# A change to a kernel

A Trainium2 kernel in raw Bass. Each change is traced through the code before it is run; then its result is given, and at the end why.

## The inputs

From the reference program:

~~~python
kernel_name = 'mk_decoder_preln_d1_seqx_r4_9d57a5'
~~~

The reference program's inputs, by name, type and shape:

~~~text
x: float32 [8, 256, 1024]
ctx_4096: float32 [8, 256, 1024]
L0_attn_Win: float32 [128, 1024]
L0_attn_bin: float32 [128]
L0_attn_ln1_w: float32 [4, 128]
L0_attn_ln1_b: float32 [4, 128]
L0_attn_phz_re: float32 [4, 128]
L0_attn_phz_im: float32 [4, 128]
L0_attn_lc_re: float32 [4, 128]
L0_attn_lc_im: float32 [4, 128]
L0_attn_sc_lin: float32 [4, 128]
L0_attn_ln2_w: float32 [4, 128]
L0_attn_ln2_b: float32 [4, 128]
L0_attn_W1: float32 [4, 512, 128]
L0_attn_b1: float32 [4, 512]
L0_attn_W2: float32 [4, 128, 512]
L0_attn_b2: float32 [4, 128]
L0_attn_lnl_w: float32 [128]
L0_attn_lnl_b: float32 [128]
L0_attn_Wout: float32 [1024, 128]
L0_attn_bout: float32 [1024]
L0_xattn_conv_w: float32 [1, 2, 7]
L0_xattn_bn_gamma: float32 [1]
L0_xattn_bn_beta: float32 [1]
L0_ffn_gate_w: float32 [1024, 8]
L0_ffn_expert_w: float32 [8, 1024, 1024]
~~~

## The kernel

This version passes the check below. Parts that the changes do not touch are left out, as marked.

~~~python
from contextlib import ExitStack
import concourse.bass as bass
from concourse import mybir
F32 = mybir.dt.float32
I32 = mybir.dt.int32
U32 = mybir.dt.uint32
BF16 = mybir.dt.bfloat16
ALU = mybir.AluOpType
ACT = mybir.ActivationFunctionType
AX = mybir.AxisListType
ds = bass.ds
P = 128
BANK = 512
EPS = 1e-5
FLT_MAX = 3.4028234663852886e38
# ... lines 16 to 19 left out
def decoder_kernel(nc, x, ctx_map, w_in, b_in, ln1_w, ln1_b, phz_re, phz_im, lc_re, lc_im, sc_lin, ln2_w, ln2_b,
                   w1, b1, w2, b2, lnl_w, lnl_b, w_out, b_out, conv_w, bn_gamma, bn_beta, gate_w, expert_w, out):
    B, S, D = x.shape
# ... lines 23 to 26 left out
    N = B * S
    NT = N // P
    KD = D // P
    FT = FF // P
    CW = BANK
    CH = N // CW
    TPC = CW // P
    BPC = CW // S
    CT = S // P
    KC = crucial_count(S)
    KS = S - KC
# ... lines 38 to 47 left out
    with ctx:
        def sb(name, shape, dt=F32):
            return ctx.enter_context(nc.sbuf_tensor(name, shape, dt))
        def sem(name):
            return ctx.enter_context(nc.semaphore(name))
        X = sb("X", [P, NT, D])
        Xf = X[:, :, :].rearrange("p t d -> p (t d)")
        T = sb("T", [P, KD, N])
        Tf = T[:, :, :].rearrange("p k n -> p (k n)")
        M = sb("M", [P, KD, N], mybir.dt.bfloat16)
        H = sb("H", [P, N])
        nat = sb("nat", [P, TPC, D])
        natf = nat[:, :, :].rearrange("p u d -> p (u d)")
        fin = sb("fin", [P, 2, CW])
# ... lines 62 to 69 left out
        late = sb("late", [P, 2 * D])
        wout_t, bout_b = late[:, 0:D], late[:, D:2 * D]
# ... lines 72 to 88 left out
        cos_t = in_t(NL * S).rearrange("p (l s) -> p l s", l=NL)
        sin_t = in_t(NL * S).rearrange("p (l s) -> p l s", l=NL)
# ... lines 91 to 101 left out
        tab = in_t(4 * NL * S // 2).rearrange("p (k l s) -> p k l s", k=4, l=NL)
# ... lines 103 to 126 left out
        with nc.Block() as block:
# ... lines 128 to 203 left out
            def _(dve):
                v = nc.vector
                n_link = [0]
                def link(ins):
                    n_link[0] += 1
                    ins.then_inc(set_dve, 1)
# ... lines 210 to 238 left out
                link(v.tensor_tensor(layer_par[:, :, UR0], t_re, t_im, ALU.subtract))
# ... lines 240 to 255 left out
        def hold(eng, done, n):
            eng.wait_ge(done, n)
            eng.sem_inc(held, 1)
# ... lines 259 to 262 left out
        def row_of(q, u):
            return X[:, ds(q * TPC + u, 1), :].rearrange("p a d -> p (a d)")
        def load_row(sp, q, u):
            sp.dma_start(row_of(q, u), x2d[ds(q * CW + u * P, P), :]).then_inc(r_in[u], 16)
# ... lines 267 to 274 left out
        def ln_stats(dve, src, u, n):
            v = nc.vector
            v.bn_stats(st6[:, u, 0:6], src[:, 0:BANK])
            v.bn_stats(st6[:, u, 6:12], src[:, BANK:D]).then_inc(ln_stat, 1)
# ... lines 279 to 285 left out
        def ln_apply(dve, dst, src, u, n):
            dve.wait_ge(ln_rstd, n)
            nc.vector.tensor_scalar(dst, src, mv[:, u, 0:1], rs[:, u, 0:1], ALU.subtract, ALU.mult).then_inc(ln_out, 1)
        def products(pe, q, u):
            for n in range(2):
                pe.wait_ge(x1_done, q * 8 + 2 * u + n + 5)
                cols = slice(n * BANK, (n + 1) * BANK)
                nc.tensor.matmul(bank[2 + 2 * (u % 2) + n][:, :], yn[:, q * CW + u * P:q * CW + (u + 1) * P],
                                 wout_t[:, cols], start=True, stop=False)
                pe.wait_ge(r_bias, q * TPC + u + 1)
                nc.tensor.matmul(bank[2 + 2 * (u % 2) + n][:, :], ident[:, :], X[:, q * TPC + u, cols],
# ... lines 297 to 308 left out
        xn_t = X[:, :, :].rearrange("p t d -> p (t d)").rearrange("p (k n) -> p k n", k=KD)
        with nc.Block() as block:
            @block.sync
            def _(sp):
                with sp.Fori(0, CH) as q:
                    for u in range(TPC):
                        sp.wait_ge(emb_tp, q * 8 + 2 * u + 2)
                        sp.dma_start(nat[:, u, :], x2d[ds(q * CW + u * P, P), :]).then_inc(x_in[u], 16)
            @block.gpsimd
            def _(pool):
# ... lines 319 to 326 left out
                def angles(m):
# ... lines 328 to 333 left out
                    step(cos_t[:, :, m:2 * m], tab[:, 0, :, 0:m], tab[:, 1, :, 0:m], ALU.subtract)
                def doubled(m):
# ... lines 336 to 339 left out
                    step(c_m, t_c, t_s, ALU.subtract)
# ... lines 341 to 344 left out
                assert S == 1 << (NT // 2)
# ... lines 346 to 349 left out
            def _(dve):
                v = nc.vector
                with dve.Fori(0, CH) as q:
# ... lines 353 to 359 left out
                def link(ins):
                    n_link[0] += 1
                    ins.then_inc(tab_dve, 1)
# ... lines 363 to 376 left out
            def _(pe):
                pe.sem_inc(emb_tp, 8)
                with pe.Fori(0, CH) as q:
# ... lines 380 to 389 left out
                    for k in range(KD):
                        mm = nc.tensor.matmul(bank[4][:, :], win_t[:, k, :], xn_t[:, k, ds(q * CW, CW)], start=(k == 0), stop=(k == KD - 1))
                    mm.then_inc(emb_mm, 1)
            @block.scalar
            def _(act):
                act.sem_inc(emb_tpev, 4)
                act.sem_inc(emb_ev, 1)
                with act.Fori(0, CH) as q:
                    for u in range(TPC):
                        for h in range(2):
                            act.wait_ge(emb_tp, q * 8 + 2 * u + h + 9)
                            nc.scalar.copy(xn_t[:, 4 * h:4 * h + 4, ds(q * CW + u * P, P)],
                                           bank[2 * (u % 2) + h][:, :].rearrange("p (k n) -> p k n", k=4)).then_inc(emb_tpev, 1)
                    act.wait_ge(emb_mm, q + 1)
                    nc.scalar.activation(H[:, ds(q * CW, CW)], bank[4][:, :], ACT.Identity, bias=block_par[:, 0:1]).then_inc(emb_ev, 1)
# ... lines 405 to 409 left out
        WK = WINDOW + S
        LOW, HIGH = -0.5, 0.0
        AIM = KS - WINDOW / 2 + 0.5
        AIM_S = 2 * AIM - S
# ... lines 414 to 418 left out
        under = Tf[:, GT * WK:GT * WK + GT * S // 2].bitcast(BF16).rearrange("p (i s) -> p i s", i=GT)
        so = GT * WK + GT * S // 2
# ... lines 421 to 444 left out
        hid = Xf[:, 0:2 * FT * CW].rearrange("p (q t n) -> p q t n", q=2, t=FT)
# ... lines 446 to 456 left out
        def chunk(buf, q):
            return buf[:, q * CW:(q + 1) * CW]
        def by_seq(buf, q):
            return chunk(buf, q).rearrange("p (b s) -> p b s", b=BPC)
# ... lines 461 to 468 left out
        with nc.Block() as block:
            @block.sync
            def _(sp):
                sp.sem_inc(w1_tp, 1)
                sp.sem_inc(w2_tp, 1)
                sp.sem_inc(ctx_tp, 8)
                sp.sem_inc(x1_done, 8)
                with sp.Fori(0, NL) as l:
# ... lines 477 to 488 left out
            def _(pool):
                g = nc.gpsimd
                def power(q, n, ve_done, done):
                    pool.wait_ge(ve_done, n)
                    g.tensor_tensor(rs[:, q, :], ve[:, q, :], neg_half[:, 0:TPC], ALU.pow).then_inc(done, 1)
# ... lines 494 to 496 left out
                def chained(g_, n, done):
                    pool.wait_ge(sel_pool, g_ * CHAIN + n + 1)
                    pool.sem_inc(done, 1)
# ... lines 500 to 509 left out
                def third_threshold(g_):
                    pool.wait_ge(s0_sum, g_ * (2 * GT) + 2 * GT)
                    for n, how in enumerate((
                            (rise, s_hi, s_lo, ALU.subtract),
# ... lines 514 to 517 left out
                            (miss, c_aim, s_lo, ALU.subtract),
# ... lines 519 to 523 left out
                def last_threshold(g_):
# ... lines 525 to 528 left out
                    for n, how in enumerate((
                            (rise, rise, side, ALU.mult),
                            (rise, rise, s_lo, ALU.add),
                            (rise, rise, s_1, ALU.subtract),
                            (width, width, side, ALU.mult),
                            (width, width, t_lo, ALU.add),
                            (width, width, t_1, ALU.subtract),
# ... lines 536 to 540 left out
                            (miss, c_aim, s_1, ALU.subtract),
# ... lines 542 to 545 left out
                def layer(l):
                    sin_l = sin_t[:, ds(l, 1), :].to_broadcast([P, BPC, S])
# ... lines 548 to 553 left out
                    if not isinstance(l, int):
# ... lines 555 to 563 left out
                for dst, val in ((c_low, LOW), (c_width, HIGH - LOW), (c_one, 1.0), (c_aim, AIM_S), (c_inv, -1.0)):
                    ins = g.memset(dst, val)
                ins.then_inc(sel_pool, 1)
# ... lines 567 to 569 left out
                with pool.Fori(1, NL) as l:
# ... lines 571 to 575 left out
            def _(pe):
# ... lines 577 to 590 left out
                with pe.Fori(0, NL) as l:
# ... lines 592 to 621 left out
                    def fill(n):
# ... lines 623 to 627 left out
                        for k in (2 * j, 2 * j + 1):
                            for h in range(CT):
                                mm = nc.tensor.transpose(bank[HD[j % 2]][:, (k % 2) * S + h * P:(k % 2) * S + (h + 1) * P],
# ... lines 631 to 686 left out
            def _(act):
                a = nc.scalar
                def square(q, done):
                    a.activation(chunk(sq, q), chunk(H, q), ACT.Square).then_inc(done, 1)
                act.sem_inc(hid_act, 2)
                act.sem_inc(ctx_set, 2)
                for q in range(CH):
                    square(q, sq1)
                def masks(g):
                    hold(act, round_rep, (g + 1) * (QUICK * GT) + GT)
                    for u in range(2):
                        a.activation(M[:, :, ds((g * 2 + u) * S, S)], w[:, u * KD:(u + 1) * KD, WINDOW:WK][:, :, ::-1], ACT.Relu,
                                     scale=1e-30, bias=ones[:, 0:1]).then_inc(mask_done, 1)
                def layer(l):
# ... lines 701 to 718 left out
                    def count_signs(thr, sums, done, i):
                        u, k = divmod(i, KD)
                        a.activation(M[:, k, ds((l * 2 + u) * S, S)], cT[:, ds((l % 2) * 2 + u, 1), k, :].rearrange("p a s -> p (a s)"), ACT.Sign,
                                     scale=-1.0, bias=thr[:, i:i + 1], accum_out=sums[:, i:i + 1]).then_inc(done, 1)
                    def search(q):
                        if q == 0 and not isinstance(l, int):
# ... lines 725 to 751 left out
                with act.Fori(2, NL) as l:
# ... lines 753 to 758 left out
            def _(dve):
# ... lines 760 to 762 left out
                def stats(g, first):
                    for i in range(first, first + 4):
# ... lines 765 to 779 left out
                def without_under(g):
                    hold(dve, mask_done, g * 2 + 2)
                    for u in range(2):
                        hold(dve, counted, g * GT + (u + 1) * KD + 1)
                        v.scalar_tensor_tensor(w[:, u * KD:(u + 1) * KD, WINDOW:WK], under[:, u * KD:(u + 1) * KD, :], -FLT_MAX,
                                               cT[:, ds((g % 2) * 2 + u, 1), :, :].rearrange("p a k s -> p (a k) s"), ALU.mult, ALU.subtract).then_inc(w_set, 1)
                def fill_pads(g):
# ... lines 787 to 791 left out
                    v.tensor_scalar(pad_neg, pad01, -1.0, FLT_MAX, ALU.add, ALU.mult).then_inc(sel_small, 1)
# ... lines 793 to 795 left out
                    v.scalar_tensor_tensor(pad01, pad01, FLT_MAX, pad_neg, ALU.mult, ALU.add).then_inc(sel_small, 1)
                    hold(dve, sel_small, g * 6 + 4)
                    v.tensor_reduce(off_max[:, ds(g, 1)], off[:, :], AX.X, ALU.max).then_inc(sel_small, 1)
                    hold(dve, sel_small, g * 6 + 5)
                    hold(dve, w_set, g * 2 + 6)
                def take(n_before, pads, part, tiles=range(GT)):
                    for i in tiles:
# ... lines 803 to 806 left out
                        else:
                            v.match_replace(w[:, i, pads:], top8[:, i, :], w[:, i, pads:], -FLT_MAX).then_inc(round_rep, 1)
                def plus_eps(q, n, var_done, done):
                    dve.wait_ge(var_done, n)
                    v.tensor_scalar(ve[:, q, :], bank[VAR[q % 2]][:, 0:TPC], EPS, None, ALU.add).then_inc(done, 1)
                def scale(q, n, bc_done, done):
                    dve.wait_ge(bc_done, n)
                    v.tensor_tensor(chunk(yn, q), chunk(H, q), bank[BC[q % 2]][:, :], ALU.mult).then_inc(done, 1)
                dve.sem_inc(counted, 1)
                dve.sem_inc(mask_done, 2)
                dve.sem_inc(round_rep, GT)
                dve.sem_inc(w_set, 4)
                dve.sem_inc(t0_set, 1)
# ... lines 820 to 823 left out
                def layer(l):
                    back = not isinstance(l, int) or l > 0
                    rounds = not isinstance(l, int)
                    base = l * CH
                    cos_l = cos_t[:, ds(l, 1), :].to_broadcast([P, BPC, S])
# ... lines 829 to 834 left out
                    rho = cur[:, RHO:RHO + 1].to_broadcast([P, S])
# ... lines 836 to 838 left out
                    def scan(q):
                        dve.wait_ge(a_in, base + q + 1)
                        dve.wait_ge(b_in, base + q + 1)
                        for b in range(BPC):
                            for buf, first in ((a_buf, UR0), (b_buf, UI0)):
                                part = buf[:, q * CW + b * S:q * CW + (b + 1) * S]
                                sc = v.tensor_tensor_scan(part, rho, part, cur[:, first:first + 1], ALU.mult, ALU.add)
# ... lines 846 to 921 left out
                with dve.Fori(2, NL) as l:
                    layer(l)
                g = NG - 1
                take(((g - 1) * QUICK + 1) * GT, 0, 0, range(8, 16))
                take(((g - 1) * QUICK + 1) * GT, 0, 1)
                for u in range(2):
                    counts(g, u)
                without_under(g)
                fill_pads(g)
                for r in range(QUICK):
                    for part in range(2):
                        take((g * QUICK + r) * GT, 0, part)
                hold(dve, sel_small, NG * 6)
                v.tensor_reduce(off_one, off_max, AX.X, ALU.max).then_inc(sel_small, 1)
                hold(dve, sel_small, NG * 6 + 1)
                v.tensor_scalar(off_any, off_one, float((WINDOW // 2) ** 2), None, ALU.is_gt).then_inc(off_set, 1)
                hold(dve, off_mm, 1)
                v.tensor_copy(off_i[:, :], bank[0][:, 0:1]).then_inc(sel_small, 1)
        free = TPC * D
        cin_all = Xf[:, free:free + CT * D].rearrange("p (h l) -> p h l", h=CT)
        WA = S + PADS
        w_all = Xf[:, free + CT * D:free + CT * D + KD * WA].rearrange("p (i s) -> p i s", i=KD)
        assert free + CT * D + KD * WA <= 3 * free
        top_all = Xf[:, 3 * free:3 * free + KD * 8].rearrange("p (i s) -> p i s", i=KD)
        all_in, all_tp, all_w, all_max, all_rep, all_mask = (sem(n) for n in ("all_in", "all_tp", "all_w", "all_max", "all_rep", "all_mask"))
        with nc.Block() as block:
            @block.sync
            def _(sp):
                missed = sp.value_load(off_i[0:1, 0:1], min_val=0, max_val=P)
                with sp.If(missed > 0):
                    sp.sem_inc(all_tp, 1)
                    with sp.Fori(0, B) as b:
                        sp.wait_ge(all_tp, b + 1)
                        sp.dma_start(cin_all, ctx_map[ds(b, 1), :, :].rearrange("a (h p) l -> p (a h) l", p=P)).then_inc(all_in, 16)
            @block.tensor
            def _(pe):
                missed = pe.value_load(off_i[0:1, 0:1], min_val=0, max_val=P)
                with pe.If(missed > 0):
                    with pe.Fori(0, B) as b:
                        pe.wait_ge(all_in, b * 16 + 16)
                        pe.wait_ge(all_w, b * 5 + 1)
                        for k in range(KD):
                            for h in range(CT):
                                mm = nc.tensor.transpose(bank[k // 2][:, (k % 2) * S + h * P:(k % 2) * S + (h + 1) * P],
                                                         cin_all[:, h, k * P:(k + 1) * P], ident[:, :])
                        mm.then_inc(all_tp, 1)
            @block.vector
            def _(dve):
                v = nc.vector
                missed = dve.value_load(off_i[0:1, 0:1], min_val=0, max_val=P)
                with dve.If(missed > 0):
                    dve.sem_inc(all_w, 1)
                    dve.sem_inc(all_mask, 1)
                    dve.sem_inc(all_rep, KD)
                    with dve.Fori(0, B) as b:
                        hold(dve, all_mask, b + 1)
                        v.memset(w_all[:, :, 0:PADS], FLT_MAX).then_inc(all_w, 1)
                        hold(dve, all_tp, b + 2)
                        for j in range(4):
                            v.tensor_scalar(w_all[:, 2 * j:2 * j + 2, PADS:WA], bank[j][:, :].rearrange("p (k s) -> p k s", k=2)[:, :, ::-1],
                                            -1.0, None, ALU.mult).then_inc(all_w, 1)
                        hold(dve, all_w, b * 5 + 6)
                        with dve.Fori(0, ROUNDS) as r:
                            n = (b * ROUNDS + r) * KD
                            for i in range(KD):
                                hold(dve, all_rep, n + i + 1)
                                v.max(top_all[:, i, :], w_all[:, i, :]).then_inc(all_max, 1)
                            for i in range(KD):
                                hold(dve, all_max, n + i + 1)
                                v.match_replace(w_all[:, i, :], top_all[:, i, :], w_all[:, i, :], -FLT_MAX).then_inc(all_rep, 1)
                        hold(dve, all_rep, b * (ROUNDS * KD) + (ROUNDS + 1) * KD)
                        v.tensor_scalar(M[:, :, ds(b * S, S)], w_all[:, :, PADS:WA][:, :, ::-1], -FLT_MAX, None, ALU.is_gt).then_inc(all_mask, 1)
        UN = TPC
        KU = KD // 2
        ring = [nat[:, 2 + u, :] for u in range(2)]
        crux = [H[:, u * KU * S:(u + 1) * KU * S].rearrange("p (k s) -> p k s", k=KU) for u in range(2)]
        rest = fin[:, :, :].rearrange("p a n -> p (a n)").rearrange("p (k s) -> p k s", k=KU)
        pooled = ewide[:, 0:4 * KD * B].rearrange("p (m i k b) -> p m i k b", m=2, i=2, k=KD)
        logits = sb("logits", [P, NT, E])
        assert E == KD
        totals = logits[:, :, :].rearrange("p t e -> p (t e)").rearrange("p (k t) -> p k t", k=KD)
# ... lines 1003 to 1013 stand in the diff
                with sp.Fori(1, CH) as q:
                    for u in range(TPC):
                        sp.wait_ge(x1_done, q * 8 + 2 * u + 2)
# ... lines 1017 to 1039 stand in the diff
                def sums(q, j):
                    hold(act, cr_mul, q * UN + j + 1)
                    hold(act, cr_sum, q * UN + j + 2)
                    for k in range(KU):
                        ins = a.activation(junk[k], crux[j % 2][:, k, :], ACT.Copy,
                                           accum_out=pooled[:, 1, 0, (j % 2) * KU + k, ds(q * BPC + j // 2, 1)])
                    ins.then_inc(cr_sum, 1)
                def tiles(q, pools):
                    for u in range(TPC):
                        if pools:
                            sums(q - 1, u)
                        for h in range(2):
                            act.wait_ge(x1_tp, q * 8 + 2 * u + h + 5)
                            for j in range(4):
                                ins = a.activation(T[:, 4 * h + j, ds(q * CW + u * P, P)], bank[6 + h][:, j * P:(j + 1) * P], ACT.Copy,
                                                   accum_out=totals[:, 4 * h + j, ds(q * TPC + u, 1)])
                            ins.then_inc(x1_tpev, 1)
                        if not isinstance(q, int) or q < CH - 1 or u < 2:
                            rows(act, q + (u + 2) // TPC, (u + 2) % TPC)
                act.sem_inc(x1_tpev, 2)
                act.sem_inc(cr_sum, 2)
                tiles(0, False)
                with act.Fori(1, CH - 1) as q:
                    tiles(q, True)
                tiles(CH - 1, True)
                for j in range(UN):
                    sums(CH - 1, j)
            @block.tensor
            def _(pe):
                def turned(q, u):
                    pe.wait_ge(ln_out, q * TPC + u + NT + 1)
                    for h in range(2):
                        pe.wait_ge(x1_tpev, q * 8 + 2 * u + h + 1)
                        for j in range(4):
                            k = 4 * h + j
                            mm = nc.tensor.transpose(bank[6 + h][:, j * P:(j + 1) * P], ring[u % 2][:, k * P:(k + 1) * P], ident[:, :])
                        mm.then_inc(x1_tp, 1)
                for t in range(NT + 2):
                    if 2 <= t < NT:
                        products(pe, *divmod(t, TPC))
                    if t >= 2:
                        turned(*divmod(t - 2, TPC))
# ... lines 1082 to 1105 stand in the diff
                        if u == 0 and late:
                            maxima(q - 2, UN - 1)
                        if u > 0 and pools:
                            crucial(q - 1, u)
                        hold(dve, x1_done, q * 8 + 2 * u + 10)
                        ln_stats(dve, row_of(q, u), u, q * TPC + u + NT + 1)
                        if pools:
                            if u == 0:
                                crucial(q - 1, u)
# ... lines 1115 to 1125 stand in the diff
                crucial(CH - 1, 0)
                for j in range(UN):
                    if j + 1 < UN:
                        crucial(CH - 1, j + 1)
                    maxima(CH - 1, j)
# ... lines 1131 to 1136 stand in the diff
                v.tensor_tensor(avg[1], avg[1], avg[0], ALU.subtract).then_inc(av_set, 1)
                dve.wait_ge(av_set, 2)
                for i, n in enumerate((KC, KS)):
                    v.tensor_scalar(avg[i], avg[i], 1.0 / n, None, ALU.mult).then_inc(av_set, 1)
        lo = 0
        def in_late(*shape):
            nonlocal lo
            n = 1
            for s in shape:
                n *= s
            lo += n
            flat = late[:, lo - n:lo]
            names = "abcd"[:len(shape)]
            return flat.rearrange(f"p ({' '.join(names)}) -> p {' '.join(names)}", **dict(zip(names, shape)))
        z = in_late(2, KD * B)
        zz = in_late(2, KD * B)
        gsum = in_late(2)
        gmean = in_late(2)
        gvar = in_late(2)
        grs = in_late(2)
        g_dve, g_pe, g_pool, g_act = (sem(n) for n in ("g_dve", "g_pe", "g_pool", "g_act"))
        CNT = D * B
        with nc.Block() as block:
            @block.tensor
            def _(pe):
                pin = pooled[:, :, :, :, :].rearrange("p m i k b -> p m i (k b)")
                zb = bank[0][:, 0:2 * KD * B].rearrange("p (i n) -> p i n", i=2)
                edge = B
                for c in range(2):
                    nc.tensor.matmul(zb[:, :, :], band[:, c, P:2 * P], pin[:, c, :, :], start=(c == 0), stop=False, skip_group_check=True)
                for c in range(2):
                    for i in range(2):
                        nc.tensor.matmul(zb[:, i, edge:], band[:, c, 2 * P:3 * P], pin[:, c, i, 0:KD * B - edge], start=False, stop=False, skip_group_check=True)
                        mm = nc.tensor.matmul(zb[:, i, 0:KD * B - edge], band[:, c, 0:P], pin[:, c, i, edge:], start=False, stop=(c == 1 and i == 1),
                                              skip_group_check=True)
                mm.then_inc(g_pe, 1)
                pe.wait_ge(g_dve, 2)
                nc.tensor.matmul(bank[1][:, 0:2], ones[:, :], gsum[:, :], start=True, stop=True).then_inc(g_pe, 1)
                pe.wait_ge(g_dve, 6)
                nc.tensor.matmul(bank[2][:, 0:2], ones[:, :], gsum[:, :], start=True, stop=True).then_inc(g_pe, 1)
            @block.gpsimd
            def _(pool):
                pool.wait_ge(g_dve, 7)
                nc.gpsimd.tensor_tensor(grs[:, :], gvar[:, :], neg_half[:, 0:2], ALU.pow).then_inc(g_pool, 1)
            @block.scalar
            def _(act):
                act.wait_ge(g_dve, 10)
                nc.scalar.activation(z[:, :, :], z[:, :, :], ACT.Sigmoid).then_inc(g_act, 1)
            @block.vector
            def _(dve):
                v = nc.vector
                n_link = [0]
                def link(ins):
                    n_link[0] += 1
                    ins.then_inc(g_dve, 1)
                    dve.wait_ge(g_dve, n_link[0])
                dve.wait_ge(g_pe, 1)
                link(v.tensor_copy(z[:, :, :], bank[0][:, 0:2 * KD * B].rearrange("p (i n) -> p i n", i=2)))
                link(v.tensor_reduce(gsum[:, :], z[:, :, :], AX.X, ALU.add))
                dve.wait_ge(g_pe, 2)
                link(v.tensor_scalar(gmean[:, :], bank[1][:, 0:2], 1.0 / CNT, None, ALU.mult))
                link(v.tensor_tensor(z[:, :, :], z[:, :, :], gmean[:, :].unsqueeze(2).to_broadcast([P, 2, KD * B]), ALU.subtract))
                link(v.tensor_tensor(zz[:, :, :], z[:, :, :], z[:, :, :], ALU.mult))
                link(v.tensor_reduce(gsum[:, :], zz[:, :, :], AX.X, ALU.add))
                dve.wait_ge(g_pe, 3)
                link(v.tensor_scalar(gvar[:, :], bank[2][:, 0:2], 1.0 / CNT, EPS, ALU.mult, ALU.add))
                dve.wait_ge(g_pool, 1)
                link(v.tensor_tensor(z[:, :, :], z[:, :, :], grs[:, :].unsqueeze(2).to_broadcast([P, 2, KD * B]), ALU.mult))
                link(v.tensor_scalar(z[:, :, :], z[:, :, :], bn_gb[:, 0:1], bn_gb[:, 1:2], ALU.mult, ALU.add))
                link(v.tensor_scalar(z[:, :, :], z[:, :, :], 0.0, None, ALU.max))
                dve.wait_ge(g_act, 1)
                link(v.tensor_tensor(z[:, 0, :], z[:, 0, :], z[:, 1, :], ALU.subtract))
        gsel = [natf[:, u * N:(u + 1) * N].rearrange("p (k s) -> p k s", k=KD) for u in range(2)]
        nring = [H[:, u * D:(u + 1) * D] for u in range(2)]
        xt = [fin[:, :, :].rearrange("p a n -> p (a n)").rearrange("p (k n) -> p k n", k=KD),
              late[:, D:2 * D].rearrange("p (k n) -> p k n", k=KD)]
        assert lo <= D
        wslot = Tf.rearrange("p (w k n) -> p w k n", w=2, k=KD)
        out_init = sem("out_init")
        w_in_sem = [sem(f"w_in{w}") for w in range(2)]
# ... lines 1217 to 1221 left out
        def peeled(body):
            def run(eng):
                for b in range(2):
                    body(b, b)
                with eng.Fori(1, B // 2 - 1) as i:
# ... lines 1227 to 1231 left out
        with nc.Block() as block:
            @block.sync
            def _(sp):
                with sp.Fori(0, B) as b:
                    for h in range(CT):
                        t = b * CT + h
                        sp.wait_ge(x2_done, t * 2 + 6)
                        sp.dma_start(out[ds(t * P, P), :], X[:, ds(t, 1), :].rearrange("p a d -> p (a d)")).then_inc(out_init, 16)
                        sp.wait_ge(ln_out, t + 2 * NT + 1)
                        sp.dma_start(x_nrm[ds(t * P, P), :], nring[h]).then_inc(nrm_st[h], 16)
                sp.dma_start(out[N:N + P, :], X[:, 0, :]).then_inc(out_init, 16)
# ... lines 1243 to 1246 left out
            def _(pool):
                def gated(b, par, h):
                    hold(pool, gmul, b + 1)
                    part = gsel[par][:, h * KU:(h + 1) * KU, :]
                    nc.gpsimd.tensor_tensor(part, part, T[:, h * KU:(h + 1) * KU, ds(b * S, S)], ALU.mult).then_inc(gm_done, 1)
                def step(b, par):
                    for h in range(2):
                        if not isinstance(b, int) or b < B - 1:
# ... lines 1255 to 1260 left out
            def _(act):
                a = nc.scalar
                def gates_of(b, par):
                    hold(act, back_mm, b * 2 + 2)
                    for k in range(KD):
                        ins = a.activation(gsel[par][:, k, :], M[:, k, ds(b * S, S)], ACT.Identity,
                                           scale=z[:, 0, ds(k * B + b, 1)], bias=z[:, 1, ds(k * B + b, 1)])
                    ins.then_inc(gmul, 1)
# ... lines 1269 to 1274 left out
                def step(b, par):
                    if not isinstance(b, int) or b > 0:
                        copies(b - 1, 0)
                    if not isinstance(b, int) or b < B - 2:
                        gates_of(b + 2, par)
                    if not isinstance(b, int) or b > 0:
                        copies(b - 1, 1)
                act.sem_inc(back_mm, 4)
                act.sem_inc(l_tpev, 2)
# ... lines 1284 to 1289 left out
            def _(pe):
# ... lines 1291 to 1312 left out
                def step(b, par):
                    back(b, par)
                    if not isinstance(b, int) or b > 0:
                        forth(b - 1, 0)
                        if not isinstance(b, int) or b > 1:
# ... lines 1318 to 1320 left out
                pe.sem_inc(l_mm, 2)
# ... lines 1322 to 1328 left out
            def _(dve):
                v = nc.vector
                def row_at(t):
                    return X[:, ds(t, 1), :].rearrange("p a d -> p (a d)")
# ... lines 1333 to 1345 left out
                def step(b, par):
                    residual(b, par, 0)
                    if not isinstance(b, int) or b > 0:
# ... lines 1349 to 1351 left out
                for u in range(2):
                    dve.sem_inc(nrm_st[u], 16)
                dve.sem_inc(l_tp, 4)
                dve.sem_inc(x2_done, 4)
# ... lines 1356 to 1359 left out
        Mf = M[:, :, :].rearrange("p k n -> p (k n)").bitcast(F32)
# ... lines 1361 to 1374 left out
        first = small(NT)
# ... lines 1376 to 1407 left out
        with nc.Block() as block:
# ... lines 1409 to 1424 left out
            def _(dve):
                v = nc.vector
                n_link = [0]
                def link(ins):
                    n_link[0] += 1
                    ins.then_inc(r_dve, 1)
# ... lines 1431 to 1433 left out
                link(v.tensor_reduce(best[:, 0, :], logits[:, :, :], AX.X, ALU.max))
                link(v.tensor_tensor(eq[:, :, :], logits[:, :, :], over_e(best[:, 0, :]), ALU.is_equal))
                link(v.tensor_tensor(eq[:, :, :], eq[:, :, :], rev_e[:, :, :], ALU.mult))
                link(v.tensor_reduce(first[:, :], eq[:, :, :], AX.X, ALU.max))
                link(v.tensor_tensor(hot[:, 0, :, :], eq[:, :, :], over_e(first[:, :]), ALU.is_equal))
                link(v.scalar_tensor_tensor(masked[:, :, :], hot[:, 0, :, :], -FLT_MAX, logits[:, :, :], ALU.mult, ALU.add))
                link(v.tensor_reduce(best[:, 1, :], masked[:, :, :], AX.X, ALU.max))
                link(v.tensor_tensor(eq[:, :, :], masked[:, :, :], over_e(best[:, 1, :]), ALU.is_equal))
                link(v.tensor_tensor(eq[:, :, :], eq[:, :, :], rev_e[:, :, :], ALU.mult))
                link(v.tensor_reduce(first[:, :], eq[:, :, :], AX.X, ALU.max))
                link(v.tensor_tensor(hot[:, 1, :, :], eq[:, :, :], over_e(first[:, :]), ALU.is_equal))
                link(v.tensor_tensor(either[:, :, :], hot[:, 0, :, :], hot[:, 1, :, :], ALU.add))
                assert n_link[0] == 12
                link(v.tensor_tensor(e2[:, :], best[:, 1, :], best[:, 0, :], ALU.subtract))
# ... lines 1448 to 1456 left out
                link(v.tensor_reduce(need[:, :], full[:, :, :], AX.X, ALU.add))
                link(v.tensor_tensor_scan(end[:, :], ones[:, 0:E], need[:, :], 0.0, ALU.mult, ALU.add))
                link(v.tensor_tensor(begin[:, :], end[:, :], need[:, :], ALU.subtract))
                link(v.tensor_tensor(upto[:, :, :], upto[:, :, :], tot[:, :, :], ALU.subtract))
# ... lines 1461 to 1463 left out
                for k in range(2):
                    link(v.tensor_tensor(eq[:, :, :], hot[:, k, :, :], place[:, :, :], ALU.mult))
                    link(v.tensor_reduce(pos[:, k, :], eq[:, :, :], AX.X, ALU.add))
# ... lines 1467 to 1473 left out
                link(v.tensor_reduce(who[:, :], past[:, :, :].rearrange("p e s -> p s e"), AX.X, ALU.add))
# ... lines 1475 to 1479 left out
                for k in range(2):
# ... lines 1481 to 1486 left out
                    dve.sem_inc(hot_set, 1)
# ... lines 1488 to 1506 left out
        with nc.Block() as block:
            @block.sync
            def _(sp):
                for w in range(2):
                    sp.wait_ge(w_in_sem[w], 16)
                    sp.sem_inc(w_ready, 1)
                with sp.Fori(0, E // 2 - 1) as i:
# ... lines 1514 to 1517 left out
                    for w in range(2):
                        sp.wait_ge(w_in_sem[w], i * 16 + 32)
                        sp.sem_inc(w_ready, 1)
            @block.gpsimd
            def _(pool):
# ... lines 1523 to 1528 left out
                def scatter(j, u, first=False):
                    pool.wait_ge(y_act, j + IN_FLIGHT + 1)
                    pool.wait_ge(y_dve, j + IN_FLIGHT + 1)
                    if not first:
                        pool.wait_ge(y_out, j * 16)
                    pool.sem_inc(held, 1)
# ... lines 1535 to 1541 left out
                for u in range(IN_FLIGHT):
                    gather(IN_FLIGHT + u, u)
                    scatter(u, u, first=u == 0)
                with pool.Fori(2, ITER) as i:
# ... lines 1546 to 1559 left out
            def _(pe):
# ... lines 1561 to 1582 left out
                pe.sem_inc(xg_tp, 6)
                pe.sem_inc(tile_mm, 1)
                turned(0, 0)
                with pe.Fori(0, ITER - 1) as i:
# ... lines 1587 to 1599 left out
            def _(act):
# ... lines 1601 to 1608 left out
                act.sem_inc(xg_tpev, 2)
                act.sem_inc(y_act, IN_FLIGHT)
                copies(0, 0)
                with act.Fori(0, ITER - 1) as i:
# ... lines 1613 to 1626 left out
            def _(dve):
# ... lines 1628 to 1637 left out
                dve.sem_inc(y_dve, IN_FLIGHT)
# ... lines 1639 to 1641 left out
                with dve.Fori(0, ITER) as i:
# ... lines 1643 to 1673 left out
~~~

## The check

Each version is built for the chip and then run in the instruction-level simulator with its race detector on. The run must end, and the outputs must be finite and agree with the reference within bounds. A version can fail by a data race, a semaphore race, a deadlock, NaN or inf, wrong values, a read of memory that it has not written, or a refusal by the build. The simulator fills memory that was never written with NaN and refuses most reads of bytes that still belong to an earlier tile.

## Change 1, to the kernel above

~~~diff
--- before.py
+++ after.py
@@ -1003,11 +1003,12 @@
         spill = sb("spill", [P, KU // 2, S], BF16)
         junk = [bank[1][:, k * S:(k + 1) * S] for k in range(KU // 2)] + [spill[:, k, :] for k in range(KU // 2)]
         x1_tp, x1_tpev = (sem(n) for n in ("x1_tp", "x1_tpev"))
-        cr_mul, cr_max, cr_sum, re_sub, re_max, av_set = (sem(n) for n in ("cr_mul", "cr_max", "cr_sum", "re_sub", "re_max", "av_set"))
+        cr_mul, cr_sum, re_max, av_set = (sem(n) for n in ("cr_mul", "cr_sum", "re_max", "av_set"))
         def unit(buf, q, j):
-            return buf[:, (j % 2) * KU:(j % 2 + 1) * KU, ds(q * CW + (j // 2) * S, S)]
+            first = q * CW + (j // 2) * S
+            return buf[:, (j % 2) * KU:(j % 2 + 1) * KU, first:first + S]
         def pool_at(m, i, q, j):
-            return pooled[:, m, i, (j % 2) * KU:(j % 2 + 1) * KU, ds(q * BPC + j // 2, 1)].rearrange("p k b -> p (k b)")
+            return pooled[:, m, i, (j % 2) * KU:(j % 2 + 1) * KU, q * BPC + j // 2]
         with nc.Block() as block:
             @block.sync
             def _(sp):
@@ -1017,23 +1018,15 @@
                         load_row(sp, q, u)
             @block.gpsimd
             def _(pool):
-                def others(q, j):
-                    pool.wait_ge(cr_mul, q * UN + j + 1)
-                    hold(pool, re_max, q * UN + j + 1)
-                    nc.gpsimd.tensor_tensor(rest, unit(T, q, j), crux[j % 2], ALU.subtract).then_inc(re_sub, 1)
                 def tiles(q):
                     for u in range(TPC):
                         ln_pow(pool, u, q * TPC + u + NT + 1)
-                        if not isinstance(q, int) or q > 0:
-                            others(q - 1, u)
                         if not isinstance(q, int) or q < CH - 1 or u < TPC - AHEAD:
                             add_bias(pool, q + (u + AHEAD) // TPC, (u + AHEAD) % TPC)
                 tiles(0)
                 with pool.Fori(1, CH - 1) as q:
                     tiles(q)
                 tiles(CH - 1)
-                for j in range(UN):
-                    others(CH - 1, j)
             @block.scalar
             def _(act):
                 a = nc.scalar
@@ -1082,24 +1075,29 @@
             @block.vector
             def _(dve):
                 v = nc.vector
-                def largest(src, i, q, j, done):
-                    v.tensor_reduce(pool_at(0, i, q, j), src, AX.X, ALU.max).then_inc(done, 1)
                 def crucial(q, j):
                     hold(dve, x1_tpev, q * 8 + 10)
                     hold(dve, cr_sum, q * UN + j + 1)
-                    hold(dve, cr_max, q * UN + j + 1)
-                    v.tensor_tensor(crux[j % 2], unit(T, q, j), unit(M, q, j), ALU.mult).then_inc(cr_mul, 1)
+                    if q * UN + j > 1:
+                        hold(dve, re_max, q * UN + j - 1)
+                    for k in range(KU):
+                        ins = v.tensor_tensor_reduce(crux[j % 2][:, k, :], unit(T, q, j)[:, k, :], unit(M, q, j)[:, k, :], 1.0, -FLT_MAX, ALU.mult, ALU.max,
+                                                     pool_at(0, 0, q, j)[:, k:k + 1])
+                    ins.then_inc(cr_mul, 1)
                 def maxima(q, j):
                     dve.wait_ge(cr_mul, q * UN + j + 1)
-                    largest(crux[j % 2], 0, q, j, cr_max)
-                    dve.wait_ge(re_sub, q * UN + j + 1)
-                    largest(rest, 1, q, j, re_max)
+                    if q * UN + j > 0:
+                        hold(dve, re_max, q * UN + j)
+                    for k in range(KU):
+                        ins = v.tensor_tensor_reduce(rest[:, k, :], unit(T, q, j)[:, k, :], crux[j % 2][:, k, :], 1.0, -FLT_MAX, ALU.subtract, ALU.max,
+                                                     pool_at(0, 1, q, j)[:, k:k + 1])
+                    ins.then_inc(re_max, 1)
                 def normed(q, u):
                     hold(dve, x1_tp, q * 8 + 2 * u + 2)
                     ln_apply(dve, ring[u % 2], row_of(q, u), u, q * TPC + u + NT + 1)
                 def tiles(q):
-                    pools = not isinstance(q, int) or q > 0
-                    late = not isinstance(q, int) or q > 1
+                    pools = q > 0
+                    late = q > 1
                     for u in range(TPC):
                         if u > 0 or pools:
                             normed(q - (u == 0), (u - 1) % TPC)
@@ -1115,11 +1113,7 @@
                             else:
                                 maxima(q - 1, u - 1)
                 dve.sem_inc(x1_tp, 4)
-                dve.sem_inc(cr_max, 2)
-                dve.sem_inc(re_max, 1)
-                tiles(0)
-                tiles(1)
-                with dve.Fori(2, CH) as q:
+                for q in range(CH):
                     tiles(q)
                 normed(CH - 1, TPC - 1)
                 maxima(CH - 2, UN - 1)
@@ -1131,6 +1125,7 @@
                 avg = [pooled[:, 1, i, :, :] for i in range(2)]
                 dve.wait_ge(x1_tpev, 2 * NT + 2)
                 dve.wait_ge(cr_sum, NT + 2)
+                hold(dve, re_max, NT)
                 v.tensor_reduce(avg[1].rearrange("p k b -> p b k"), totals[:, :, :].rearrange("p k (b h) -> p b k h", h=CT),
                                 AX.X, ALU.add).then_inc(av_set, 1)
                 dve.wait_ge(av_set, 1)
~~~

### Trace

1. Hunks in order.
- Names: semaphores `cr_max` and `re_sub` go away. `unit` and `pool_at` take plain integer indices instead of `ds`.
- gpsimd: `others` is removed with its two waits, its write of `rest` and its `re_sub` increment.
- vector helpers: `largest` is removed. `crucial` and `maxima` become KU fused `tensor_tensor_reduce` instructions each, writing `crux`/`rest` and columns of `pooled`.
- vector driver: the initial `cr_max` (2) and `re_max` (1) increments go away, and `Fori(2, CH)` becomes a Python loop.
- vector tail: `hold(dve, re_max, NT)` is added.

2. Sizes. `assert S == 1 << (NT // 2)`, together with two `k` blocks of S filling a 512-column bank, gives S=256 and NT=16. Hence N=2048, CH=4, TPC=UN=4, BPC=2 and B=8. `xn_t` views X with KD planes and banks are copied as four 128-column planes per half, so KD=8 and KU=4. `crux[u]` is 4*256=1024 columns of H (2048), and `rest` is the 1024 columns of `fin`. Nothing is newly allocated, so space does not move.

3. Does any caller still give `unit` or `pool_at` a loop register? `unit` was used by `others` (removed) and `crucial`; it is now used by `crucial` and `maxima`. The scalar engine's `sums` indexes `pooled` itself, with `ds(q * BPC + j // 2, 1)`. On the vector queue `for q in range(CH)` gives integers, and `CH - 1` and `CH - 2` are integers in the tail. For q=3, j=3, `first` is 3*512+256=1792 and ends at 2048, the edge of N; the pooled column is 3*2+1=7, inside B=8. `pools = q > 0` and `late = q > 1` are ordinary Booleans. The register question closes here.

4. Operands. `crux[j % 2][:, k, :]`, T and M slices are each [128,256]; M is bf16 and T fp32, the mixture that the old product also read. For subtract, both inputs are fp32. `pool_at(...)[:, k:k+1]` is [128,1], a legal shape for an accumulator output. All tensors start at partition 0, so the Trainium skill's Vector page condition for a hang, two SBUF inputs starting in different quadrants, is not met. M and T values are only read.
The arguments read as scale 1.0, initial -FLT_MAX, op0, op1, accumulator. The builder's exact signature is not printed and the Trainium skill does not give it, so this remains an uncertainty.

5. Arithmetic. Old: product, then max over S for each plane; then T minus crux, then max. New: the same product and difference, multiplied by 1.0, and the running max started from -FLT_MAX, below any finite value. Each k gets its own column, so the per-plane maxima match. The subtraction order is T first and crux second, as in `others`.

6. Unit order on the vector queue, n=q*4+j:
- tiles(0): no pooling.
- tiles(1): crucial 0; crucial 1, maxima 0; crucial 2, maxima 1; crucial 3, maxima 2.
- tiles(2): maxima 3 first (`late`), crucial 4, then crucial 5, maxima 4, and so on.
- tail: maxima 11, crucial 12, crucial 13, maxima 12, crucial 14, maxima 13, crucial 15, maxima 14, maxima 15.

7. Could `crux` be overwritten while maxima still reads it? Unit n reuses the buffer of n-2. `hold(dve, re_max, q * UN + j - 1)` asks for n-1 completed maxima, units 0..n-2. With no initial increment, n=2 needs 1 (maxima 0 has been issued), n=4 needs 3 (issued), n=13 needs 12 (maxima 11 issued just before), n=15 needs 14. Units 0 and 1 skip the wait, having no predecessor. The read through which the old `cr_max` protected crux is now inside the maxima that raises `re_max`. The gpsimd reader no longer exists, and the scalar reader is covered by `hold(dve, cr_sum, q * UN + j + 1)`: an initial 2 leaves n-1 real sums, again units 0..n-2. All three readers are accounted for.

8. Read after write of `crux`: `dve.wait_ge(cr_mul, q * UN + j + 1)` comes before the subtraction. Only the fourth product raises `cr_mul`; do the first three finish by then? The PSUM page of the Trainium skill calls the VectorE queue strict FIFO, and the Vector page makes the next operation wait for the pipe to empty, while warning that this is no read-after-write fence without a semaphore. Here the semaphore is on the last of four ordered writes, a whole instruction behind each earlier one, and the reader waits for it. This also orders the scalar reads in `sums`, which wait on the same count.

9. `rest` is rewritten each unit. For n>0, `hold(dve, re_max, q * UN + j)` requires all n earlier maxima. The four instructions within a unit use distinct k planes. The removed gpsimd write took its cross-engine hazard away with it.

10. Semaphore ownership: `re_max` rises only on vector, 16 times, and is waited on only there. `cr_mul` rises 16 times on vector and scalar waits for 1..16. Every self-wait names earlier instructions in step 6. There is no ambiguous increment.

11. Removed gpsimd waits: did `ln_pow` or `add_bias` lean on them? In the old order `others(0,0)` came after `ln_pow` of (1,0), which therefore never had its shelter. `ln_pow` bodies are not printed; the visible counterpart is `ln_stat` raised after each statistic, and `normed` for the old row stands ahead of `ln_stats` on the FIFO vector queue: (0,0) is normalised at q=0,u=1, long before stats (1,0). `rs` reuse is ordered by that chain. The X rows are distinct per t, and products waits on `r_bias`.

12. Deadlock through scalar: `sums(0,0)` at tiles(1),u=0 waits for crucial 0, which needs `x1_tpev` 10, that is 2 plus eight copies of tiles(0). The last needs normed(0,3), issued first in vector tiles(1). Crucial 2 needs `cr_sum` 3, sums 0, whose input is ready. The cycle is absent, and maxima has lost its dependence on gpsimd.

13. Tail: `hold(dve, re_max, NT)` needs 16, reached by maxima 15. Scalar writes `pooled[:, 1, 0]`, vector maxima write `pooled[:, 0]`, so they are disjoint. `dve.wait_ge(cr_sum, NT + 2)` still guards the averages.

14. Weighing: no fault is found. The riskiest new access is the overwrite of `crux[j % 2]` by the fused product, and `hold(dve, re_max, q * UN + j - 1)` with the `cr_sum` hold closes it. What is left is whether the builder accepts `tensor_tensor_reduce` in this argument form. The forecast is a pass.

Verdict before the run: it passes the check (chance of passing: 77 in 100).

### Result

The version passed the check. It also gave the right result on a Trainium2 chip.

## Why change 1 passed

A near version failed with a data race:

~~~text
RaceCondition: Single-core race (core 0)
WRITE(H) without proper synchronization with prior op READ(H) which is DVE instruction #879, but this WRITE is only synchronized with DVE instructions through #878.
Prior Instruction I-5559 : DVE TENSOR_TENSOR_REDUCE_SUB_MAX wait:S[cr_mul]>=1 out=[dt.float32@fin_set:[[1024, 128], [1, 256]], dt.float32@ewide_set+64:[[390, 128], [8, 1]]] in=[dt.float32@T_set:[[16384, 128], [1, 256]], dt.float32@H_set:[[2048, 128], [1, 256]], -340282346638528860000000000000000000000, 1] isa_opcode=174 verify=True op_name=TENSOR_TENSOR_REDUCE_SUB_MAX rd1_en=True subdim=0 shape=CustomDveShape.TTSS imm2=0.0 row=2 perf_max=0 stateful=False 
[cut]
~~~

From that version to this one:

~~~diff
--- before.py
+++ after.py
@@ -1004,5 +1004,5 @@
         junk = [bank[1][:, k * S:(k + 1) * S] for k in range(KU // 2)] + [spill[:, k, :] for k in range(KU // 2)]
         x1_tp, x1_tpev = (sem(n) for n in ("x1_tp", "x1_tpev"))
-        cr_mul, cr_sum, av_set = (sem(n) for n in ("cr_mul", "cr_sum", "av_set"))
+        cr_mul, cr_sum, re_max, av_set = (sem(n) for n in ("cr_mul", "cr_sum", "re_max", "av_set"))
         def unit(buf, q, j):
             first = q * CW + (j // 2) * S
@@ -1079,4 +1079,6 @@
                     hold(dve, x1_tpev, q * 8 + 10)
                     hold(dve, cr_sum, q * UN + j + 1)
+                    if q * UN + j > 1:
+                        hold(dve, re_max, q * UN + j - 1)
                     for k in range(KU):
                         ins = v.tensor_tensor_reduce(crux[j % 2][:, k, :], unit(T, q, j)[:, k, :], unit(M, q, j)[:, k, :], 1.0, -FLT_MAX, ALU.mult, ALU.max,
@@ -1085,7 +1087,10 @@
                 def maxima(q, j):
                     dve.wait_ge(cr_mul, q * UN + j + 1)
+                    if q * UN + j > 0:
+                        hold(dve, re_max, q * UN + j)
                     for k in range(KU):
-                        v.tensor_tensor_reduce(rest[:, k, :], unit(T, q, j)[:, k, :], crux[j % 2][:, k, :], 1.0, -FLT_MAX, ALU.subtract, ALU.max,
-                                               pool_at(0, 1, q, j)[:, k:k + 1])
+                        ins = v.tensor_tensor_reduce(rest[:, k, :], unit(T, q, j)[:, k, :], crux[j % 2][:, k, :], 1.0, -FLT_MAX, ALU.subtract, ALU.max,
+                                                     pool_at(0, 1, q, j)[:, k:k + 1])
+                    ins.then_inc(re_max, 1)
                 def normed(q, u):
                     hold(dve, x1_tp, q * 8 + 2 * u + 2)
@@ -1121,4 +1126,5 @@
                 dve.wait_ge(x1_tpev, 2 * NT + 2)
                 dve.wait_ge(cr_sum, NT + 2)
+                hold(dve, re_max, NT)
                 v.tensor_reduce(avg[1].rearrange("p k b -> p b k"), totals[:, :, :].rearrange("p k (b h) -> p b k h", h=CT),
                                 AX.X, ALU.add).then_inc(av_set, 1)
~~~

The weak place is the reuse of `crux`, two halves of H. Unit n writes `crux[j % 2]`, which unit n-2's `maxima` still reads, and both instructions now sit on the vector queue. The line that keeps it right is `hold(dve, re_max, q * UN + j - 1)`: with no initial increment it demands n-1 finished maxima, units 0 to n-2. Unit 2 needs 1 and unit 15 needs 14, and each was issued earlier.

The near version lacked `re_max`. Its message names I-5559, a subtract-max reading H at offset 0 and writing `fin` at offset 0, with `wait:S[cr_mul]>=1`: that is `maxima` of unit 0, plane k=0. The unsynchronized write to H is then very likely the product of `crucial` unit 2; the message does not print it. The rule comes from the message: program order on DVE did not count as order between a read and a later write. The Trainium skill's Vector engine page measures only stale reads after writes without a semaphore, so harm on a chip from this write-after-read was not run.

In the kernel before the change, the `cr_max` hold covered the vector read, and `dve.wait_ge(re_sub, q * UN + j + 1)` covered the gpsimd read.

The trace in hindsight. The forecast was right. Step 7 decided it: it asked whether `crux` could be overwritten while `maxima` reads it and closed it with the `re_max` hold, the very line whose absence raced. Its counts recompute: unit 4 needs 3, unit 13 needs 12, unit 15 needs 14, and the tail needs 16 from 16 units. Shapes agree with the message: H rows of 2048, `fin` rows of 1024, and offset 64 for i=1. One sentence of step 7 is false: the maximum over `crux` that the old `cr_max` followed is not inside `maxima` now but inside the fused product of `crucial`, and the read of `crux` in `maxima` is the subtraction that gpsimd made before; the conclusion of step 7 still stands, because the `re_max` hold covers that subtraction. Step 4's doubt about the argument form is settled by the pass and by the message's instruction. Step 11 rested partly on the left-out body of `ln_pow`.

To carry over. When a consumer moves from another engine onto the producer's queue, check that a wait which covers its last read, or an explicit drain, still gates the next overwrite of the shared buffer, because this race detector does not take vector program order alone as order between a read and a later write.
